# A change to a kernel

A Trainium2 kernel in raw Bass. Each change is traced through the code before it is run; then its result is given, and at the end why.

## The inputs

From the reference program:

~~~python
kernel_name = 'mk_gnn_resnorm_d4_gnn_r8_8d980d'
~~~

The reference program's inputs, by name, type and shape:

~~~text
x: float32 [6250, 128]
src: int32 [106250]
dst: int32 [106250]
edge_attr_128: float32 [106250, 128]
L0_gnn_Wq: float32 [128, 128]
L0_gnn_Wk: float32 [128, 128]
L0_gnn_Wv: float32 [128, 128]
L0_gnn_Wnode: float32 [128, 128]
L0_gnn_Wedge: float32 [8, 128]
L0_gnn_Wgate: float32 [8, 128]
L1_gnn_W: float32 [128, 128]
L1_gnn_att_src: float32 [4, 32]
L1_gnn_att_dst: float32 [4, 32]
L2_gnn_W_src: float32 [128, 128]
L2_gnn_W_dst: float32 [128, 128]
L2_gnn_att: float32 [4, 32]
L2_gnn_bias: float32 [128]
L2_gnn_bn_gamma: float32 [128]
L2_gnn_bn_beta: float32 [128]
L3_gnn_Wq: float32 [64, 128]
L3_gnn_bq: float32 [64]
L3_gnn_Wk: float32 [64, 128]
L3_gnn_bk: float32 [64]
L3_gnn_Wv: float32 [64, 128]
L3_gnn_bv: float32 [64]
~~~

## The kernel

This version passes the check below. Parts that the changes do not touch are left out, as marked.

~~~python
from contextlib import ExitStack
import concourse.bass as bass
from concourse import mybir
F32 = mybir.dt.float32
BF16 = mybir.dt.bfloat16
I32 = mybir.dt.int32
ALU = mybir.AluOpType
ACT = mybir.ActivationFunctionType
X_AXIS = mybir.AxisListType.X
P = 128
N = 6250
E = 106250
F = 128
# ... lines 14 to 16 left out
GT = 7
NG = T // GT
SLOTS = 8
RING = 8
BATCH = 2
QS = RING // BATCH
BJ = BATCH * SLOTS
BUCKETS = 64
BLK = 250
# ... lines 26 to 51 left out
def build(nc, x, src, dst, edge_attr, w, out):
    ctx = ExitStack()
    with ctx:
        c = Core()
        c.nc = nc
        def sb(name, shape, dt=F32, where=ctx):
            return where.enter_context(nc.sbuf_tensor(name, shape, dt))
        def sem(name, where=ctx):
            return where.enter_context(nc.semaphore(name))
        c.sb, c.sem = sb, sem
# ... lines 62 to 67 left out
        c.edge_gate = dram("edge_gate", [E + SLOTS, 16])
# ... lines 69 to 77 left out
        c.K = sb("K", [P, T, KW])
        c.O = sb("O", [P, T * O_W])
        c.M = sb("M", [P, T, 8])
# ... lines 81 to 87 left out
        c.slot = sb("slot", [P, SLOTS])
        c.diag = sb("diag", [P, P])
        c.ident = sb("ident", [P, P])
        c.ones = sb("ones", [P, P])
        c.valid = sb("valid", [P, P])
        c.eps = sb("eps", [P, 1])
        c.pos = sb("pos", [P, T], I32)
        c.pass_sems = ([sem(f"rec{u}") for u in range(QS)], sem("batch"), sem("lg"), sem("ex"), sem("weighed"), sem("acc"), sem("taken"), sem("here"))
        c.project_sems = tuple(Signal(sem("p_" + n)) for n in ("summed", "rooted", "scaled", "normed", "turned", "copied", "mm", "st",
                                                               "kept", "rows", "folded", "x", "scored"))
        c.table_sems = [Signal(sem(f"p_out{i}")) for i in range(2)]
        c.y_out = sem("y_out")
        c.stored = [sem(f"stored{q}") for q in range(QS)]
        constants(c)
        prepare(c)
        load_weights(c)
        first_tables(c)
# ... lines 105 to 115 left out
def constants(c):
    nc = c.nc
    iota_done, made = c.sem("iota_done"), c.sem("const_made")
    with nc.Block() as block:
        @block.gpsimd
        def _(pool):
            nc.gpsimd.iota(c.slot[:], pattern=[[1, SLOTS]], base=0, channel_multiplier=0,
                           allow_small_or_imprecise_dtypes=True)
            nc.gpsimd.iota(c.diag[:], pattern=[[1, P]], base=0, channel_multiplier=-1,
                           allow_small_or_imprecise_dtypes=True).then_inc(iota_done, 1)
        @block.vector
        def _(dve):
# ... lines 128 to 133 left out
            nc.vector.tensor_scalar(c.ident[:], c.diag[:], 0.0, None, ALU.is_equal)
# ... lines 135 to 144 left out
def prepare(c):
    nc, w, sem = c.nc, c.w, c.sem
    with ExitStack() as local:
        sb = lambda n, s, d=F32: c.sb(n, s, d, local)
        ps = lambda n, s: local.enter_context(nc.psum_tensor(n, s, F32))
# ... lines 150 to 173 left out
        rows = sb("rows", [P, 2, GT, BLK], I32)
        node_done, blk_done, rows_used = sem("node_done"), sem("blk_done"), sem("rows_used")
        rows_in = [sem(f"rows_in{i}") for i in range(2)]
        B, CH = BUCKETS, BUCKETS * T // CHUNKS
# ... lines 178 to 185 left out
        hot = sb("hot", [P, B, T], BF16)
# ... lines 187 to 204 left out
        LW = LIST_W
# ... lines 206 to 211 left out
        item = sb("item", [P, LW])
# ... lines 213 to 215 left out
        base = sb("base", [P, LW])
# ... lines 217 to 219 left out
        nb_f = sb("nb", [1, 1])
        nb_i = sb("nbi", [1, 1], I32)
        before = sb("before", [P, P])
# ... lines 223 to 225 left out
        tr, dj_done, bcast, meta_done, meta_out, rows_done, rows_sum = (
# ... lines 227 to 241 left out
        with nc.Block() as block:
            @block.sync
            def _(sp):
# ... lines 245 to 250 left out
                sp.dma_start(heads[:], c.samples_d.to_broadcast([P, NBLK])).then_inc(heads_in, 16)
# ... lines 252 to 255 left out
                sp.dma_start(c.edge_gate[E:E + SLOTS, :].rearrange("(o a) b -> o (a b)", o=1), zeros[:]).then_inc(pads, 16)
# ... lines 257 to 265 left out
            def _(pe):
# ... lines 267 to 283 left out
                def rows_before():
                    pe.wait_ge(rows_done, 1)
# ... lines 286 to 318 left out
            def _(act):
                act.wait_ge(w_ready, 1)
                nc.scalar.copy(w_egT[:], pT[0][:, 0, 0:16])
                nc.scalar.copy(featT[:, 0, 0, 0:E_TAIL], pT[0][:, 1, 0:E_TAIL]).then_inc(w_t, 1)
# ... lines 323 to 336 left out
                for i in range(ESTEPS):
                    for q, (a, b) in enumerate(((0, 4), (4, 8), (8, ER))):
# ... lines 339 to 341 left out
                        nc.scalar.copy(featT[:, i % 2, a:b, :], pT[q][:, 0:b - a, :]).then_inc(tr_copied, 1)
# ... lines 343 to 415 left out
            def _(dve):
# ... lines 417 to 551 left out
                last.then_inc(rows_done, 1)
# ... lines 553 to 599 left out
def held(c, eng):
    eng.sem_inc(c.passed, 1)
# ... lines 602 to 616 left out
TABLE_W = [2 * F + 1, F + 4, F + 4, 64 + F]
def load_weights(c):
# ... lines 619 to 625 left out
    c.bkq = c.sb("bkq", [P, F])
    w_in, turned = c.sem("w_in"), c.sem("w_turned")
    with ExitStack() as local:
# ... lines 629 to 633 left out
        with nc.Block() as block:
            @block.sync
            def _(sp):
# ... lines 637 to 645 left out
                for to, of in ((att1[:, 0, :], flat(w["L1_gnn_att_src"])), (att1[:, 1, :], flat(w["L1_gnn_att_dst"])),
# ... lines 647 to 649 left out
                    sp.dma_start(to, of.to_broadcast(list(to.shape))).then_inc(w_in, 16)
# ... lines 651 to 674 left out
class Signal:
    def __init__(self, sem):
        self.sem, self.base = sem, 0
def first_tables(c):
    nc = c.nc
    R = TABLE_W[0]
    BANKS = 5
    with ExitStack() as local:
        sb = lambda n, s, d=F32: c.sb("ft_" + n, s, d, local)
        ps = lambda n, s: local.enter_context(nc.psum_tensor("ft_" + n, s, F32))
        xn = sb("xn", [P, T, F])
        xT = sb("xT", [P, 3, F])
        st = sb("st", [P, 2, GT, R])
        pX = [ps(f"pX{i}", [P, 512]) for i in range(2)]
        pW = [ps(f"pW{i}", [P, 512]) for i in range(BANKS)]
        x_in = [c.sem(f"ft_x{g}") for g in range(NG)]
        blank = c.sem("ft_blank")
        (_, _, _, _, turned, copied, mm_done, _, keys_done, rows_done, _, _, _) = c.project_sems
        tab_out = c.table_sems
        units = [(0, t) for t in range(T)] + [(1, t) for t in range(T)]
        with nc.Block() as block:
            @block.sync
            def _(sp):
# ... lines 698 to 702 left out
                sp.dma_start(xn[0:LAST, T - 1, :], c.x[(T - 1) * P:N, :]).then_inc(x_in[NG - 1], 16)
                for g in range(NG):
                    sp.wait_ge(rows_done.sem, (g + 1) * (GT + 1))
                    sp.dma_start(c.tab[0][g * GT * P:(g + 1) * GT * P, :].rearrange("(t p) r -> p t r", p=P),
                                 st[:, g % 2, :, :]).then_inc(tab_out[g % 2].sem, 16)
                for i in range(2):
                    sp.wait_ge(tab_out[i].sem, 16 * ((NG + 1 - i) // 2))
            @block.tensor
            def _(pe):
                def turn(u):
                    natural, t = units[u][0] == 0, units[u][1]
                    if natural and t % GT == 0:
                        pe.wait_ge(x_in[t // GT], 32 if t // GT == NG - 1 else 16)
# ... lines 716 to 719 left out
                for u, (kind, t) in enumerate(units):
# ... lines 721 to 723 left out
                    if u >= BANKS:
                        old_kind, old_t = units[u - BANKS]
                        if old_kind == 0:
                            pe.wait_ge(rows_done.sem, old_t + 2 + old_t // GT)
# ... lines 728 to 733 left out
            def _(act):
                for u in range(len(units)):
# ... lines 736 to 738 left out
                    nc.scalar.copy(xT[:, u % 3, :], pX[u % 2][:, 0:F]).then_inc(copied.sem, 1)
            @block.vector
            def _(dve):
                v = nc.vector
                v.memset(xn[:, T - 1, :], 0.0).then_inc(blank, 1)
                for u, (kind, t) in enumerate(units):
                    g = t // GT
                    if kind == 0 and t % GT == 0 and g >= 2:
                        dve.wait_ge(tab_out[g % 2].sem, 16 * (g // 2))
                    if kind == 0 and t % GT == 0:
                        v.tensor_copy(st[:].bitcast(I32)[:, g % 2, :, 2 * F], c.pos[:, g * GT:(g + 1) * GT]).then_inc(rows_done.sem, 1)
                    dve.wait_ge(mm_done.sem, u + 1)
                    if kind == 0:
                        v.tensor_copy(st[:, g % 2, t % GT, 0:2 * F], pW[u % BANKS][:, 0:2 * F]).then_inc(rows_done.sem, 1)
                    else:
                        v.tensor_copy(c.K[:, t, 0:F], pW[u % BANKS][:, 0:F]).then_inc(keys_done.sem, 1)
# ... lines 755 to 757 left out
    rows_done.base += T + NG
    for i in range(2):
        tab_out[i].base += 16 * ((NG + 1 - i) // 2)
def project(c, layer):
    nc = c.nc
    last = layer == 5
    R = 0 if last else TABLE_W[layer]
    col, width = PROJECTED.get(layer, (0, 0))
    products = width > 0
    tag = f"pr{layer}_"
    BANKS = 5
    with ExitStack() as local:
# ... lines 770 to 776 stand in the diff
        rstd = sb("rstd", [P, 2, GT])
        shift = sb("shift", [P, 2, GT])
        recip = sb("recip", [P, GT * 4])
        z = sb("z", [P, 2, GT, F]) if layer == 2 else None
        dots = sb("dots", [P, GT * 4])
        pX = [ps(f"pX{i}", [P, 512]) for i in range(2)] if products else None
        pW = [ps(f"pW{i}", [P, 512]) for i in range(BANKS)] if products else None
        (summed, rooted, scaled, normed, turned, copied, mm_done, st_done, kept, rows_done, folded, x_out, scored) = c.project_sems
        tab_out = c.table_sems
        O4 = sums_view(c, 4)
        with nc.Block() as block:
# ... lines 788 to 796 left out
            else:
                @block.sync
                def _(sp):
                    def rows_of(g, a, b):
                        return c.tab[layer][g * GT * P:(g + 1) * GT * P, a:b].rearrange("(t p) r -> p t r", p=P)
                    for g in range(NG):
                        if layer == 3:
# ... lines 804 to 813 stand in the diff
                        sp.wait_ge(x_out.sem, x_out.base + 16 * NG)
            if products:
                @block.tensor
                def _(pe):
                    def turn(t):
# ... lines 819 to 823 left out
                    for t in range(T):
# ... lines 825 to 827 left out
                        if t >= BANKS:
                            if layer == 3:
                                pe.wait_ge(rows_done.sem, rows_done.base + t - BANKS + 1)
                            else:
                                pe.wait_ge(kept.sem, kept.base + t - BANKS + 1)
                        nc.tensor.matmul(pW[t % BANKS][:, 0:width], xT[:, t % 3, :], c.wt[:, col:col + width],
                                         start=True, stop=True).then_inc(mm_done.sem, 1)
            if layer in (1, 2):
                @block.gpsimd
                def _(pool):
                    for g in range(NG):
                        o = O4[:, g * GT:(g + 1) * GT, :].rearrange("p t (h w) -> p t h w", h=4)
                        pool.wait_ge(st_done.sem, st_done.base + (g + 1) * GT)
                        if layer == 2:
# ... lines 842 to 854 stand in the diff
                def root(g):
                    act.wait_ge(summed.sem, summed.base + g + 1)
                    nc.scalar.activation(rstd[:, g % 2, :], mv[:, g % 2, :, 1], ACT.Sqrt, bias=c.eps[:]).then_inc(rooted.sem, 1)
# ... lines 858 to 863 left out
                def turned_tile(t):
                    act.wait_ge(turned.sem, turned.base + t + 1)
                    if t >= 3:
                        act.wait_ge(mm_done.sem, mm_done.base + t - 2)
# ... lines 868 to 879 stand in the diff
                for g in range(NG):
                    for k in range(GT):
                        t = g * GT + k
                        if products:
                            turned_tile(t)
                            if layer != 3 and t >= 1:
                                table_row(t - 1)
                        if k == 1 and g + 2 < NG:
                            root(g + 2)
                    if g + 2 < NG:
                        norm(g + 2)
                if layer in (1, 2):
                    table_row(T - 1)
            @block.vector
            def _(dve):
                v = nc.vector
                def sums(g):
                    a, b = g * GT, (g + 1) * GT
                    x = c.X[:, a:b, :]
                    if layer == 2:
# ... lines 900 to 904 left out
                        v.tensor_tensor(tmp[:].rearrange("p t (h d) -> p (t h) d", h=4), o[:, :, 0:F // 4],
                                        recip[:].unsqueeze(2).to_broadcast([P, GT * 4, F // 4]), ALU.mult)
                        dve.drain()
                    if layer == 3:
                        v.tensor_tensor(tmp[:], c.K[:, a:b, 0:F], over_tiles(c.gamma[:], [P, GT, F]), ALU.mult)
# ... lines 910 to 914 left out
                    if layer == 5:
                        o = c.K[:, a:b, :]
# ... lines 917 to 927 left out
                    if layer in (2, 3):
# ... lines 929 to 936 left out
                def scales(g):
                    dve.wait_ge(rooted.sem, rooted.base + g + 1)
                    v.reciprocal(rstd[:, g % 2, :], rstd[:, g % 2, :])
                    dve.drain()
                    v.scalar_tensor_tensor(shift[:, g % 2, :], mv[:, g % 2, :, 0], -1.0, rstd[:, g % 2, :], ALU.mult, ALU.mult
# ... lines 942 to 949 stand in the diff
                            dve.wait_ge(mm_done.sem, mm_done.base + t + 1)
                        else:
                            dve.wait_ge(st_done.sem, st_done.base + t + 1)
                        if layer == 1:
                            v.tensor_copy(c.K[:, t, F:F + 4], W[:, F + 4:F + 8]).then_inc(kept.sem, 1)
                        elif layer == 2:
# ... lines 956 to 966 stand in the diff
                        v.tensor_reduce(dots[:], z[:, g % 2, :, :].rearrange("p t (h d) -> p (t h) d", h=4), X_AXIS, ALU.add)
                        dve.drain()
                        v.tensor_tensor(M, M, dots[:].rearrange("p (t h) -> p t h", h=4), ALU.add)
                    else:
                        dve.drain()
                        v.scalar_tensor_tensor(M, M, 0.2, M, ALU.mult, ALU.max)
                    dve.drain().then_inc(folded.sem, 1)
# ... lines 974 to 976 left out
                for g in range(NG):
                    if g + 2 < NG:
                        sums(g + 2)
# ... lines 980 to 985 stand in the diff
    if products:
        for s in (turned, copied, mm_done):
            s.base += T
        for i in range(2):
            tab_out[i].base += 16 * ((NG + 1 - i) // 2)
    if layer in (1, 2):
        st_done.base += T
        kept.base += T
        rows_done.base += NG
        folded.base += NG
    if layer == 3:
        rows_done.base += T
        x_out.base += 16 * NG
def over_tiles(a, dims):
    return a.unsqueeze(1).to_broadcast(dims)
def flat_rows(c):
    return c.O[:, 0:T * F].rearrange("p (t f) -> p t f", f=F)
def node_product(c):
    nc = c.nc
    with ExitStack() as local:
        ps = lambda n, s: local.enter_context(nc.psum_tensor(n, s, F32))
# ... lines 1007 to 1009 left out
        pW = [ps(f"cW{i}", [P, 4, P]) for i in range(4)]
        staged, taken = c.sem("c0_staged"), c.sem("c0_taken")
        turned, copied, mm_done = c.project_sems[4:7]
        H, D = 8, F // 8
        with nc.Block() as block:
            @block.vector
            def _(dve):
# ... lines 1017 to 1023 left out
                def stage(g):
                    a, b = g * GT * H, (g + 1) * GT * H
                    v.tensor_tensor(og[:, g % 2, :, :].rearrange("p t (h d) -> p (t h) d", h=H), o[:, a:b, 0:D],
                                    r[:, a:b].unsqueeze(2).to_broadcast([P, GT * H, D]), ALU.mult).then_inc(staged, 1)
                def take(g):
                    for h, (a, b) in enumerate(((0, 4), (4, GT))):
                        x = c.X[:, g * GT + a:g * GT + b, :]
                        dve.wait_ge(mm_done.sem, mm_done.base + g * GT + b)
                        v.tensor_tensor(x, x, pW[(2 * g + h) % 4][:, 0:b - a, :], ALU.add).then_inc(taken, 1)
# ... lines 1033 to 1058 left out
            def _(act):
                for n in range(T):
# ... lines 1061 to 1063 left out
                    nc.scalar.copy(oT[:, n % 2, :], pX[n % 2][:, 0:F]).then_inc(copied.sem, 1)
    for s in (turned, copied, mm_done):
        s.base += T
def batch_statistics(c):
    nc = c.nc
    full = [P, T, F]
    with ExitStack() as local:
        mean = c.sb("mean", [P, F], F32, local)
# ... lines 1072 to 1074 left out
        rows_done, summed, centred, squared, var_sum, rooted = (
            c.sem("c2_" + n) for n in ("rows", "sum", "cen", "sq", "var", "root"))
        cuts = [0, 16, 32, T]
        with nc.Block() as block:
            @block.vector
            def _(dve):
                v = nc.vector
                H, D = 4, F // 4
# ... lines 1083 to 1088 left out
                for a, b in zip(cuts, cuts[1:]):
# ... lines 1090 to 1093 left out
                    v.tensor_tensor(k, k, over_tiles(c.bias[:], [P, b - a, F]), ALU.add).then_inc(rows_done, 1)
# ... lines 1095 to 1097 left out
                for a, b in zip(cuts, cuts[1:]):
                    v.tensor_tensor(c.K[:, a:b, 0:F], c.K[:, a:b, 0:F], over_tiles(mean[:], [P, b - a, F]), ALU.subtract).then_inc(centred, 1)
# ... lines 1100 to 1115 left out
            def _(act):
                sq = flat_rows(c)
                for n, (a, b) in enumerate(zip(cuts, cuts[1:])):
                    act.wait_ge(centred, n + 1)
                    nc.scalar.activation(sq[:, a:b, :], c.K[:, a:b, 0:F], ACT.Square).then_inc(squared, 1)
# ... lines 1121 to 1123 left out
TABLE = {"L0": 0, "L1": 1, "L2": 2, "L3a": 3}
PASSES = ["L0", "L1", "L2", "L3a"]
# ... lines 1126 to 1129 left out
def edge_pass(c, kind):
    nc = c.nc
    H, tab = HEADS[kind], c.tab[TABLE[kind]]
    R = TABLE_W[TABLE[kind]]
    D = F // H
    tag = kind + "_"
    grand = kind == "L3a"
    rows_at = F if kind == "L0" else 0
    W = 4 * F if grand else F + H
    with ExitStack() as local:
        sb = lambda n, s, d=F32: c.sb(tag + n, s, d, local)
# ... lines 1141 to 1146 left out
        wrow = sb("wrow", [P, BATCH, SLOTS, W])
        lg = sb("lg", [P, QS, BJ + BATCH, H])
        ps = lambda n, s: local.enter_context(nc.psum_tensor(tag + n, s, F32))
# ... lines 1150 to 1155 left out
        ex_copied = c.sem(tag + "exc") if grand else None
# ... lines 1157 to 1166 left out
        rows_out = [c.sem(tag + f"wo{q}") for q in range(QS)] if grand else None
# ... lines 1168 to 1172 left out
        low_done, low_turned, low_copied = (c.sem(tag + n) if spread else None for n in ("low", "lowt", "lowc"))
# ... lines 1174 to 1176 left out
        rec_in, batch_done, lg_done, ex_done, w_done, acc_done, taken, here = c.pass_sems
# ... lines 1178 to 1182 left out
        act_w_done = c.sem(tag + "aw") if grand else None
# ... lines 1184 to 1203 left out
        with nc.Block() as block:
            @block.sync
            def _(sp):
                nb = body_count(c, sp)
                kept = kept_count(c, sp) if grand else None
# ... lines 1209 to 1217 left out
                def arrived(b, q):
# ... lines 1219 to 1222 left out
                    sp.sem_inc(here, 1)
# ... lines 1224 to 1272 left out
            def _(act):
# ... lines 1274 to 1281 left out
                with act.Fori(0, nb) as b:
                    for q in range(QS):
# ... lines 1284 to 1296 left out
                        if spread:
                            act.wait_ge(low_turned, b * QS + (q + 1))
                            act.wait_ge(stored[q], (b + nb * n_store) * 16 + 16)
                            nc.scalar.copy(low_b[:, q, :], turned_low[0:BJ, 0:P]).then_inc(low_copied, 1)
# ... lines 1301 to 1320 left out
            def _(pe):
# ... lines 1322 to 1324 left out
                with pe.Fori(0, nb) as b:
                    for u in range(RING):
                        if spread and u % BATCH == 0:
                            pe.wait_ge(low_done, b * QS + (u // BATCH + 1))
# ... lines 1329 to 1339 left out
            def _(dve):
# ... lines 1341 to 1350 left out
                def item(i):
                    return slice(i * SLOTS, (i + 1) * SLOTS)
# ... lines 1353 to 1356 left out
                def arrive(b, q):
# ... lines 1358 to 1362 left out
                    dve.wait_ge(here, (b + nb * n_pass) * QS + (q + 1))
# ... lines 1364 to 1367 left out
                def logits(b, q):
# ... lines 1369 to 1385 left out
                    elif kind == "L1":
                        v.tensor_scalar(low_i[:], rec[:, q, 0:BJ], P - 1, None, ALU.bitwise_and)
                        dve.drain()
                        v.tensor_copy(low_f[:, q, :], low_i[:]).then_inc(low_done, 1)
# ... lines 1390 to 1418 left out
                    for i in range(BATCH):
                        M = at(c.M, q, i, H)
# ... lines 1421 to 1423 left out
                        last = v.tensor_tensor(lg[:, q, item(i), 0:H], l[:, item(i), :], over(mnew[:, i, :]), ALU.subtract)
# ... lines 1425 to 1439 left out
                def weigh(b, q, i, following=None):
                    x = got[:, q, item(i), rows_at:rows_at + F]
                    to = wrow[:, i, :, :]
                    ei = ex[:, q % 2, item(i), 0:H]
                    if grand:
                        n = H - on_act
                        v.tensor_tensor(to[:, :, 0:n * F].rearrange("p j (h f) -> p j h f", h=n), x.unsqueeze(2).to_broadcast([P, SLOTS, n, F]),
                                        ei[:, :, 0:n].unsqueeze(3).to_broadcast([P, SLOTS, n, F]), ALU.mult).then_inc(w_done, 1)
# ... lines 1448 to 1454 left out
                    else:
# ... lines 1456 to 1458 left out
                        v.tensor_tensor(parts[:, :, :, 0:D], x.rearrange("p j (h d) -> p j h d", h=H),
                                        a.unsqueeze(3).to_broadcast([P, SLOTS, H, D]), ALU.mult).then_inc(w_done, 1)
# ... lines 1461 to 1464 left out
                def add_up(b, q, i, after=None):
# ... lines 1466 to 1473 left out
                    v.tensor_tensor(o, o, acc[i][:, 0:W].rearrange("p (h d) -> p h d", h=H), ALU.add).then_inc(taken, 1)
# ... lines 1475 to 1492 left out
                def add_rows(b, q):
                    keys(q, F)
                    for i in range(BATCH):
                        last = v.tensor_tensor(prod[:, item(i), :], got[:, q, item(i), 0:F], over(kp[:, i, :]), ALU.add)
# ... lines 1497 to 1509 left out
                def body(b, again):
                    for q in range(QS):
# ... lines 1512 to 1520 left out
                        else:
                            if again:
                                held(c, dve)
# ... lines 1524 to 1526 left out
                                load_tiles(b, 1)
                            logits(b, q)
# ... lines 1529 to 1535 stand in the diff
                add_up(nb - 1, QS - 1, 0)
                add_up(nb - 1, QS - 1, 1)
def scale_pass(c):
    nc = c.nc
    H, W = 4, F + 2
    FILLS = 4 * 16
    with ExitStack() as local:
        sb = lambda n, s, d=F32: c.sb("sc_" + n, s, d, local)
        ps = lambda n, s: local.enter_context(nc.psum_tensor("sc_" + n, s, F32))
# ... lines 1545 to 1547 left out
        rows = sb("rows", [P, QS, BJ, F])
        low = sb("low", [P, QS, BJ * P], BF16)
        lane = sb("lane", [P, 1])
        tile_no = sb("tile_no", [P, T])
        hot_low = sb("hot_low", [P, 2, BJ * P], BF16)
# ... lines 1553 to 1555 left out
        picked = sb("picked", [P, BJ, T])
        tmp = sb("tmp", [P, 2, GT, F])
        w = sb("w", [P, T])
        rest = sb("rest", [P, 2, T])
        parts = sb("parts", [P, 3, T], BF16)
        lg = sb("lg", [P, 2, BJ, H])
# ... lines 1562 to 1569 stand in the diff
        sem = lambda n: c.sem("sc_" + n)
        rows_in = [sem(f"rows{q}") for q in range(QS)]
        got = [sem(f"got{q}") for q in range(QS)]
        dve_step, act_step = sem("dve_step"), sem("act_step")
        zeroed, low_done, high_in, off_done, high_done, looked, picked_done = (sem(n) for n in ("zeroed", "low", "high_in", "off", "high", "looked", "picked"))
        here, batch_done, lg_done, ex_done, weighed, acc_done, taken, _ = c.pass_sems
        passes = len(PASSES)
        maskf = rec[:].bitcast(F32)
        O = flat_rows(c)
        def item(i):
            return slice(i * SLOTS, (i + 1) * SLOTS)
        with nc.Block() as block:
            @block.sync
            def _(sp):
                nb, kept = body_count(c, sp), kept_count(c, sp)
                def fill(b, q, saved):
                    s = b * QS + q
                    row = lambda a: a[bass.ds(s, 1), :, :].rearrange("o p c -> (o p) c")
                    sp.dma_start(meta[:, q, :], c.meta_d[bass.ds(s, 1), :]).then_inc(here[q], 16)
                    sp.dma_start(rec[:, q, :], row(c.rec_d)).then_inc(here[q], 16)
                    sp.dma_start(low[:, q, :], c.low_d[bass.ds(s, 1), :].to_broadcast([P, BJ * P])).then_inc(here[q], 16)
                    sp.dma_start(raw[:, q, :, :].rearrange("p j h -> p (j h)"), row(c.logit_d)).then_inc(here[q], 16)
                    if saved:
                        sp.dma_start(rows[:, q, :, :].rearrange("p j f -> p (j f)"), row(c.rows_d)).then_inc(rows_in[q], 16)
                for q in range(QS):
                    fill(0, q, True)
                with sp.Fori(1, kept) as b:
                    for q in range(QS):
                        sp.wait_ge(batch_done, (b + nb * passes) * QS + (q + 1))
                        fill(b, q, True)
                with sp.If(kept < nb):
                    with sp.Fori(kept, nb) as b:
                        for q in range(QS):
                            sp.wait_ge(batch_done, (b + nb * passes) * QS + (q + 1))
                            fill(b, q, False)
            @block.gpsimd
            def _(pool):
                nc.gpsimd.iota(tile_no[:], pattern=[[1, T]], base=0, channel_multiplier=0, allow_small_or_imprecise_dtypes=True).then_inc(zeroed, 1)
                nc.gpsimd.memset(c.K[:], 0.0).then_inc(zeroed, 1)
                nb, kept = body_count(c, pool), kept_count(c, pool)
                def gather(n, b, q):
                    pool.wait_ge(here[q], nb * (32 * passes) + b * FILLS + FILLS)
                    held(c, pool)
                    for j in range(BJ):
                        pool.indirect_dma_start(out=rows[:, q, j, :], out_offset=None, in_=c.tab[3],
                                                in_offset=bass.IndirectOffsetOnAxis(ap=rec[:, q, j:j + 1], axis=0)).then_inc(got[q], 16)
                    pool.wait_ge(got[q], n * (16 * BJ) + 16 * BJ)
                    held(c, pool)
                    pool.sem_inc(rows_in[q], 16)
                more = more_count(c, pool)
                with pool.If(more > 0):
                    with pool.Fori(0, more) as n:
                        for q in range(QS):
                            gather(n, n + kept, q)
            @block.scalar
            def _(act):
                for g in range(NG):
                    act.wait_ge(dve_step, g + 1)
                    nc.scalar.activation(tmp[:, g % 2, :, :], tmp[:, g % 2, :, :], ACT.Square).then_inc(act_step, 1)
                act.wait_ge(dve_step, NG + 1)
                nc.scalar.activation(w[:], w[:], ACT.Sqrt).then_inc(act_step, 1)
                act.wait_ge(dve_step, NG + 2)
# ... lines 1632 to 1634 left out
                with act.Fori(0, nb) as b:
                    for q in range(QS):
                        act.wait_ge(lg_done, (b + nb * passes) * QS + (q + 1))
                        nc.scalar.activation(ex[:, q % 2, :, :], lg[:, q % 2, :, :], ACT.Exp).then_inc(ex_done, 1)
                        act.wait_ge(high_in, b * QS + (q + 1))
                        act.wait_ge(picked_done, b * QS + (q + 1))
                        for j in range(BJ):
                            away = nc.scalar.activation(hot_high[:, q % 2, j, :], tile_no[:], ACT.Abs, bias=minus_high[:, q % 2, j:j + 1])
                        away.then_inc(off_done, 1)
                        act.wait_ge(off_done, b * QS + (q + 1))
                        nc.scalar.activation(hot_high[:, q % 2, :, :], hot_high[:, q % 2, :, :], ACT.Relu, bias=c.ones[:, 0:1], scale=-1.0).then_inc(high_done, 1)
            @block.tensor
            def _(pe):
                nb = body_count(c, pe)
                def look(b, q):
                    pe.wait_ge(low_done, b * QS + (q + 1))
                    pe.wait_ge(picked_done, b * QS + (q + 1))
                    for j in range(BJ):
                        n = j % SLOTS * T
                        for k in range(3):
                            mm = nc.tensor.matmul(found[q % 2][j // SLOTS][:, n:n + T], hot_low[:, q % 2, j * P:(j + 1) * P], parts[:, k, :],
                                                  start=k == 0, stop=k == 2)
                    mm.then_inc(looked, 1)
                def add_slots(b, q):
                    for i in range(BATCH):
                        pe.wait_ge(weighed, (b + nb * passes) * RING + (BATCH + q * BATCH + i + 1))
                        pe.wait_ge(taken, (b + nb * passes) * RING + (BATCH + q * BATCH + i + 1))
                        for j in range(SLOTS):
                            mm = nc.tensor.matmul(acc[q % 2][i][:, 0:W], c.ident[:], wrow[:, q % 2, i, j, :],
                                                  start=j == 0, stop=j == SLOTS - 1)
# ... lines 1665 to 1673 left out
                with pe.Fori(1, nb) as b:
                    body(b, True)
                add_slots(nb - 1, QS - 1)
            @block.vector
            def _(dve):
                v = nc.vector
                dve.sem_inc(picked_done, 2)
                dve.sem_inc(taken, 2 * BATCH)
                dve.sem_inc(weighed, BATCH)
                v.tensor_scalar(lane[:], c.diag[:, 0:1], -1.0, None, ALU.mult)
                def diff(g):
                    a, b = g * GT, (g + 1) * GT
                    v.tensor_tensor(tmp[:, g % 2, :, :], O[:, a:b, :], c.X[:, a:b, :], ALU.subtract).then_inc(dve_step, 1)
                diff(0)
                for g in range(NG):
                    if g + 1 < NG:
# ... lines 1690 to 1693 left out
                    v.tensor_reduce(w[:, g * GT:(g + 1) * GT], tmp[:, g % 2, :, :], X_AXIS, ALU.add)
                    dve.drain()
                dve.sem_inc(dve_step, 1)
                dve.wait_ge(act_step, NG + 1)
                v.reciprocal(w[:], w[:]).then_inc(dve_step, 1)
                dve.wait_ge(act_step, NG + 2)
# ... lines 1700 to 1702 left out
                dve.drain()
                v.tensor_copy(parts[:, 1, :], rest[:, 0, :])
                dve.drain()
                v.tensor_tensor(rest[:, 1, :], rest[:, 0, :], parts[:, 1, :], ALU.subtract)
                dve.drain()
                v.tensor_copy(parts[:, 2, :], rest[:, 1, :])
                dve.drain()
                dve.wait_ge(zeroed, 2)
                nb = body_count(c, dve)
                tiles = {}
                def at(a, q, i, n):
                    return a[:, bass.ds(tiles[q][i], 1), 0:n].rearrange("p a f -> p (a f)")
                def over(ap):
                    return ap.unsqueeze(1).to_broadcast([P, SLOTS, ap.shape[1]])
                def load_tiles(b, q):
                    dve.wait_ge(here[q], nb * (32 * passes) + b * FILLS + FILLS)
                    held(c, dve)
                    tiles[q] = two_tiles(c, dve, meta[0:1, q, 7:8])
                def arrive(b, q):
                    v.tensor_scalar(high_i[:, q % 2, :], rec[:, q, 0:BJ], 7, None, ALU.logical_shift_right)
                    dve.drain()
                    v.scalar_tensor_tensor(minus_high[:, q % 2, :], high_i[:, q % 2, :], -1.0, maskf[:, q, MASK_AT:MASK_AT + BJ], ALU.mult, ALU.add).then_inc(high_in, 1)
                    v.tensor_scalar(hot_low[:, q % 2, :], low[:, q, :], lane[:, 0:1], None, ALU.is_equal).then_inc(low_done, 1)
                    for i in range(BATCH):
                        last = v.tensor_tensor(lg[:, q % 2, item(i), :], raw[:, q, item(i), :], over(at(c.M, q, i, H)), ALU.subtract)
                    last.then_inc(lg_done, 1)
                def weigh(b, q, following=None):
                    dve.wait_ge(looked, b * QS + (q + 1))
                    dve.wait_ge(high_done, b * QS + (q + 1))
                    for i in range(BATCH):
# ... lines 1733 to 1739 stand in the diff
                    for i in range(BATCH):
                        v.tensor_tensor(share[:, item(i), :], ex[:, q % 2, item(i), :], over(at(c.rs, q, i, H)), ALU.mult)
# ... lines 1742 to 1754 stand in the diff
                def add_up(b, q):
                    for i in range(BATCH):
                        o = at(c.K, q, i, W)
                        dve.wait_ge(acc_done, (b + nb * passes) * RING + (RING + q * BATCH + i + 1))
                        v.tensor_tensor(o, o, acc[q % 2][i][:, 0:W], ALU.add).then_inc(taken, 1)
# ... lines 1760 to 1782 left out
                with dve.Fori(1, nb) as b:
# ... lines 1784 to 1803 left out
~~~

## The check

Each version is built for the chip and then run in the instruction-level simulator with its race detector on. The run must end, and the outputs must be finite and agree with the reference within bounds. A version can fail by a data race, a semaphore race, a deadlock, NaN or inf, wrong values, a read of memory that it has not written, or a refusal by the build. The simulator fills memory that was never written with NaN and refuses most reads of bytes that still belong to an earlier tile.

## Change 1, to the kernel above

~~~diff
--- before.py
+++ after.py
@@ -770,7 +770,7 @@
         sb = lambda n, s, d=F32: c.sb(tag + n, s, d, local)
         ps = lambda n, s: local.enter_context(nc.psum_tensor(tag + n, s, F32))
         xT = sb("xT", [P, 3, F])
-        st = sb("st", [P, 2, GT, R if layer in (1, 2) else 64]) if products else None
+        st = sb("st", [P, 3, GT, R if layer in (1, 2) else 64]) if products else None
         tmp = sb("tmp", [P, GT, F])
         stats = sb("stats", [P, 2, GT, 6])
         mv = sb("mv", [P, 2, GT, 2])
@@ -804,10 +804,10 @@
                             sp.wait_ge(normed.sem, normed.base + (g + 1) * GT)
                             sp.dma_start(rows_of(g, 0, F), c.X[:, g * GT:(g + 1) * GT, :]).then_inc(x_out.sem, 16)
                             sp.wait_ge(rows_done.sem, rows_done.base + (g + 1) * GT)
-                            sp.dma_start(rows_of(g, F, R), st[:, g % 2, :, :]).then_inc(tab_out[g % 2].sem, 16)
+                            sp.dma_start(rows_of(g, F, R), st[:, g % 3, :, :]).then_inc(tab_out[g % 2].sem, 16)
                         else:
                             sp.wait_ge(st_done.sem, st_done.base + (g + 1) * GT)
-                            sp.dma_start(rows_of(g, 0, R), st[:, g % 2, :, :]).then_inc(tab_out[g % 2].sem, 16)
+                            sp.dma_start(rows_of(g, 0, R), st[:, g % 3, :, :]).then_inc(tab_out[g % 2].sem, 16)
                     for i in range(2):
                         sp.wait_ge(tab_out[i].sem, tab_out[i].base + 16 * ((NG + 1 - i) // 2))
                     if layer == 3:
@@ -842,13 +842,13 @@
                             pool.wait_ge(kept.sem, kept.base + (g + 1) * GT)
                             if g >= 2:
                                 pool.wait_ge(folded.sem, folded.base + g - 1)
-                            nc.gpsimd.tensor_tensor(z[:, g % 2, :, :], st[:, g % 2, :, 0:F], c.K[:, g * GT:(g + 1) * GT, 0:F], ALU.add)
+                            nc.gpsimd.tensor_tensor(z[:, g % 2, :, :], st[:, g % 3, :, 0:F], c.K[:, g * GT:(g + 1) * GT, 0:F], ALU.add)
                             pool.drain()
                             nc.gpsimd.tensor_scalar(z[:, g % 2, :, :], z[:, g % 2, :, :], 0.0, None, ALU.max)
                             pool.drain()
                             nc.gpsimd.tensor_tensor(z[:, g % 2, :, :], z[:, g % 2, :, :], over_tiles(c.att2_relu[:], [P, GT, F]), ALU.mult).then_inc(scored.sem, 1)
                         nc.gpsimd.memset(o[:, :, :, F // 4], 1.0)
-                        nc.gpsimd.tensor_copy(o[:, :, :, 0:F // 4], st[:, g % 2, :, 0:F].rearrange("p t (h d) -> p t h d", h=4)
+                        nc.gpsimd.tensor_copy(o[:, :, :, 0:F // 4], st[:, g % 3, :, 0:F].rearrange("p t (h d) -> p t h d", h=4)
                                               ).then_inc(rows_done.sem, 1)
             @block.scalar
             def _(act):
@@ -868,12 +868,12 @@
                     nc.scalar.copy(xT[:, t % 3, :], pX[t % 2][:, 0:F]).then_inc(copied.sem, 1)
                 def table_row(t):
                     g = t // GT
-                    if t % GT == 0 and g >= 2:
-                        act.wait_ge(tab_out[g % 2].sem, tab_out[g % 2].base + 16 * (g // 2))
-                        act.wait_ge(rows_done.sem, rows_done.base + g - 1)
-                        act.wait_ge(folded.sem, folded.base + g - 1)
+                    if t % GT == 0 and g >= 3:
+                        act.wait_ge(tab_out[(g - 1) % 2].sem, tab_out[(g - 1) % 2].base + 16 * ((g - 1) // 2))
+                        act.wait_ge(rows_done.sem, rows_done.base + g - 2)
+                        act.wait_ge(folded.sem, folded.base + g - 2)
                     act.wait_ge(mm_done.sem, mm_done.base + t + 1)
-                    nc.scalar.copy(st[:, g % 2, t % GT, :], pW[t % BANKS][:, 0:R]).then_inc(st_done.sem, 1)
+                    nc.scalar.copy(st[:, g % 3, t % GT, :], pW[t % BANKS][:, 0:R]).then_inc(st_done.sem, 1)
                 for g in range(2):
                     root(g)
                     norm(g)
@@ -942,8 +942,8 @@
                                            ).then_inc(scaled.sem, 1)
                 def rows(g):
                     a, b = g * GT, (g + 1) * GT
-                    if layer == 3 and g >= 2:
-                        dve.wait_ge(tab_out[g % 2].sem, tab_out[g % 2].base + 16 * (g // 2))
+                    if layer == 3 and g >= 3:
+                        dve.wait_ge(tab_out[(g - 1) % 2].sem, tab_out[(g - 1) % 2].base + 16 * ((g - 1) // 2))
                     for t in range(a, b):
                         W = pW[t % BANKS]
                         if layer == 3:
@@ -956,11 +956,11 @@
                             v.tensor_copy(c.K[:, t, :], W[:, R:R + F + 4]).then_inc(kept.sem, 1)
                         else:
                             v.tensor_tensor(c.K[:, t, 0:64], W[:, 64:F], c.bkq[:, 64:F], ALU.add)
-                            v.tensor_tensor(st[:, g % 2, t - a, :], W[:, 0:64], c.bkq[:, 0:64], ALU.add).then_inc(rows_done.sem, 1)
-                    if layer == 3:
-                        return
-                    dve.drain()
-                    M, of_dst, of_src = c.M[:, a:b, 0:4], c.K[:, a:b, F:F + 4], st[:, g % 2, :, F:F + 4]
+                            v.tensor_tensor(st[:, g % 3, t - a, :], W[:, 0:64], c.bkq[:, 0:64], ALU.add).then_inc(rows_done.sem, 1)
+                def fold(g):
+                    a, b = g * GT, (g + 1) * GT
+                    dve.drain()
+                    M, of_dst, of_src = c.M[:, a:b, 0:4], c.K[:, a:b, F:F + 4], st[:, g % 3, :, F:F + 4]
                     v.tensor_tensor(M, of_src, of_dst, ALU.add)
                     if layer == 2:
                         dve.wait_ge(scored.sem, scored.base + g + 1)
@@ -980,6 +980,10 @@
                         scales(g + 2)
                     if products:
                         rows(g)
+                    if layer in (1, 2) and g >= 1:
+                        fold(g - 1)
+                if layer in (1, 2):
+                    fold(NG - 1)
     for s in (summed, rooted, scaled):
         s.base += NG
     normed.base += T
@@ -1529,7 +1533,7 @@
                             if again:
                                 add_up(b - 1, QS - 1, 0, tiles[QS - 1][1])
                 body(0, False)
-                with dve.Fori(1, nb) as b:
+                with nc.Fori(1, nb, engines=[dve.engine], hint_back_edge=grand) as b:
                     body(b, True)
                 old_tiles()
                 finish(nb - 1, QS - 1)
@@ -1562,8 +1566,6 @@
         ex = sb("ex", [P, 2, BJ, H])
         share = sb("share", [P, BJ, H])
         mean = sb("mean", [P, BJ])
-        of_col = sb("of_col", [P, BJ])
-        watt = sb("watt", [P, BJ])
         wrow = sb("wrow", [P, 2, BATCH, SLOTS, W])
         found = [[ps(f"found{s}{i}", [P, 512]) for i in range(BATCH)] for s in range(2)]
         acc = [[ps(f"acc{s}{i}", [P, 512]) for i in range(BATCH)] for s in range(2)]
@@ -1733,7 +1735,9 @@
                         v.tensor_tensor(picked[:, item(i), :], found[q % 2][i][:, 0:SLOTS * T].rearrange("p (j t) -> p j t", t=T),
                                         hot_high[:, q % 2, item(i), :], ALU.mult)
                     dve.drain().then_inc(picked_done, 1)
-                    v.tensor_reduce(of_col[:], picked[:], X_AXIS, ALU.add)
+                    rows_to = wrow[:, q % 2, :, :, :].rearrange("p i j w -> p (i j) w")
+                    of_col, watt = rows_to[:, :, F], rows_to[:, :, F + 1]
+                    v.tensor_reduce(of_col, picked[:], X_AXIS, ALU.add)
                     dve.wait_ge(ex_done, (b + nb * passes) * QS + (q + 1))
                     dve.wait_ge(rows_in[q], b * 16 + 16)
                     held(c, dve)
@@ -1742,13 +1746,10 @@
                     dve.drain()
                     v.tensor_reduce(mean[:], share[:], X_AXIS, ALU.add)
                     dve.drain()
-                    v.tensor_tensor(watt[:], mean[:], of_col[:], ALU.mult)
+                    v.tensor_tensor(watt, mean[:], of_col, ALU.mult)
                     dve.drain()
                     for i in range(BATCH):
-                        to = wrow[:, q % 2, i, :, :]
-                        v.tensor_copy(to[:, :, F], of_col[:, item(i)])
-                        v.tensor_copy(to[:, :, F + 1], watt[:, item(i)])
-                        v.tensor_tensor(to[:, :, 0:F], rows[:, q, item(i), :], watt[:, item(i)].unsqueeze(2).to_broadcast([P, SLOTS, F]),
+                        v.tensor_tensor(rows_to[:, item(i), 0:F], rows[:, q, item(i), :], watt[:, item(i)].unsqueeze(2).to_broadcast([P, SLOTS, F]),
                                         ALU.mult).then_inc(weighed, 1)
                     if following:
                         load_tiles(*following)
~~~

### Trace

1. The hunks, in order.
 - `project`: `st` goes from 2 to 3 slots.
 - The sync DMAs read `st[:, g % 3]` but still increment `tab_out[g % 2]`.
 - Pool reads `st[:, g % 3]` for `z` and for `o`.
 - `table_row`: waits start at g >= 3, on `tab_out[(g - 1) % 2]` with 16*((g-1)//2), and on `rows_done` and `folded` with g-2. It writes slot g % 3.
 - `rows`: the layer 3 wait is changed in the same way.
 - The tail of `rows` becomes `fold(g)`, called one group late and once after the loop.
 - `edge_pass`: the Vector loop becomes `nc.Fori(..., engines=[dve.engine], hint_back_edge=grand)`.
 - `scale_pass`: `of_col` and `watt` become columns F and F+1 of `wrow[:, q % 2]`, and the two copies go.

2. Sizes: N = 6250 and P = 128 give T = 49, so with GT = 7, NG = 7. One more `st` slot costs 7*132*4 = 3696 bytes per partition in layers 1 and 2, and 7*64*4 = 1792 in layer 3. The total cannot be formed because allocations such as `KW` and `O_W` are left out. The growth is small.

3. Does the new count name the right DMA? Slot g % 3 was last used by group g-3, whose parity is that of g-1. Groups of that parity up to g-3 number (g-3)//2 + 1 = (g-1)//2.
 - g = 3: `tab_out[0]` >= 16, for group 0.
 - g = 4: `tab_out[1]` >= 16, for group 1.
 - g = 5: `tab_out[0]` >= 32, for groups 0 and 2.
 - g = 6: `tab_out[1]` >= 32, for groups 1 and 3.

 As plain totals the numbers are right.

4. Can another DMA supply those counts? At g = 3, tile 21, Activation has already issued `table_row(20)`, and that copy takes `st_done` to base + 21. The sync engine at g = 2 waits only for `st_done.base + (g + 1) * GT`, which is base + 21, and then issues group 2's DMA with `.then_inc(tab_out[g % 2].sem, 16)`, which is `tab_out[0]`. That can happen before Activation's wait `tab_out[0] >= base + 16` is met. Sync waits for no completion between group 0 and group 2, as no such line stands in its loop. Groups 0 and 2 can therefore both be in flight on `tab_out[0]` while the wait asks for 16.

5. Does queue order save this? The Trainium skill's DMA page says that completion is not FIFO per issuing engine, and that two DMAs in flight on one semaphore can meet a threshold with the later one's early engine increments. Both DMAs come from the sync queue, so issue order does not prove that group 0 has finished reading slot 0. Sixteen may be made of part of group 0's increments and part of group 2's.

6. Does another wait close it? `table_row(21)` also waits for `rows_done` >= base + 1 and `folded` >= base + 1. These come from Pool's `tensor_copy` on group 0 and the Vector engine's fold of group 0. Neither engine waits for a table DMA before incrementing. `mm_done` is from the PE, which waits on `kept`. Nothing orders group 0's store before the overwrite.

7. How did the earlier version avoid this? With g % 2, the wait before group g was on `tab_out[g % 2]`, last raised by group g-2. Group g's DMA needed `st_done` from copies after that wait, so only one DMA per semaphore was pending, g-4 having been waited for at g-2. Three slots over two semaphores lose that. g = 4 repeats the fault with groups 1 and 3; g = 5 with 2 and 4.

8. Layer 3: at g = 3 the Vector engine waits `tab_out[0]` >= base + 16. It has finished `rows(2)`, so `rows_done` is base + 21, and sync needs `normed` for group 2 and `rows_done` >= base + 21 to issue group 2. Both can be met before that wait passes. The same overlap arises.

9. Does `fold` deadlock or read stale slots? `fold(g-1)` follows `rows(g)`. Activation at group g needs `folded` >= g-2, which is fold(g-3), run after rows(g-2); rows(g-2) needs only `st_done` of group g-2. At g = 6 it needs fold(3), after rows(4). Pool in layer 2 at g needs fold(g-2), which follows rows(g-1). `fold(g)` needs `scored` >= g+1, and Pool gives that once `kept` covers rows(g). There is no cycle. The last, `fold(6)`, runs after the loop, so `folded` reaches 7 = NG, matching its base step.

10. Is `fold`'s slot still valid? fold(g-1) reads slot (g-1) % 3, next written by group g+2, which waits for `folded` >= g, that is, fold(g-1). The `folded` wait closes this. Pool's reads are held by `rows_done` >= g-2 likewise.

11. `nc.Fori(1, nb, engines=[dve.engine], hint_back_edge=grand)`: same bounds, and the body is unchanged. The Trainium skill does not say how this builder call behaves, so nothing is concluded from it.

12. `scale_pass`: the view `p (i j) w` merges i (stride 8*W) and j (stride W), giving [P, 16, 130]. `of_col` is [P, 16] fp32 at step 130. The SBUF operands are legal for the Vector engine. The writer of column F is the `tensor_reduce`; drains follow before `watt` reads it, and another stands before the row multiply.

13. Are columns F and F+1 overwritten while the PE still reads the slot? The writes now come before the `ex_done` and `rows_in` waits, where the copies came after. Those come from Activation and from the DMAs or Pool, so they carry no PE release except indirectly. The `looked` wait from the PE still stands first. The order of `look` and `add_slots` in the PE body, and of `add_up`, is in left-out lines, so whether the earlier position matters is not settled here. `weighed` is incremented by the multiply after the drained columns, so the PE reads them written.

14. Weighing: the first fault met is the wait of step 4 in `project`, layer 1, g = 3. It is a threshold that increments of two in-flight DMAs can meet. The possible overwrite of `st` slot 0 under group 0's store is its consequence, a data race by the same lack of order. Step 13 comes later in the program. The forecast is a semaphore race, reported at the `tab_out` wait.

Verdict before the run: it fails with a semaphore race (chance of passing: 9 in 100).

### Result

The version failed with a semaphore race.

~~~text
SemaphoreRace: SP (I-8546) increments semaphore 125:p_out0 from 80 to 96 and is not ordered after Activation (I-9031)'s wait for it >= 80, which can be met by SP (I-8542) (incremented it to 80) and also by this update: on hardware the wait may pass after either.
~~~

## Trying a fix

Step 4 found this race. The 80 is base 64 from `first_tables` plus group 0's 16 (SP I-8542); 96 is group 2's (I-8546); Activation I-9031 is `table_row(21)`'s wait. SP must see group g-2's store complete before issuing group g's; this needs no new semaphore. Step 8's layer 3 needs the same.

~~~diff
--- before.py
+++ after.py
@@ -805,7 +805,11 @@
                             sp.dma_start(rows_of(g, 0, F), c.X[:, g * GT:(g + 1) * GT, :]).then_inc(x_out.sem, 16)
                             sp.wait_ge(rows_done.sem, rows_done.base + (g + 1) * GT)
+                            if g >= 2:
+                                sp.wait_ge(tab_out[g % 2].sem, tab_out[g % 2].base + 16 * (g // 2))
                             sp.dma_start(rows_of(g, F, R), st[:, g % 3, :, :]).then_inc(tab_out[g % 2].sem, 16)
                         else:
                             sp.wait_ge(st_done.sem, st_done.base + (g + 1) * GT)
+                            if g >= 2:
+                                sp.wait_ge(tab_out[g % 2].sem, tab_out[g % 2].base + 16 * (g // 2))
                             sp.dma_start(rows_of(g, 0, R), st[:, g % 3, :, :]).then_inc(tab_out[g % 2].sem, 16)
                     for i in range(2):
~~~

Group g then adds to its semaphore only after groups of its parity up to g-2 have landed, so its increment is ordered after those that the slot wait counts. The added waits concern SP's own earlier stores, so they bring no cycle, and the final counts and bases stay. Three slots remain and no memory is added. The main risk is a hidden second fault, likely in `scale_pass`, where `wrow` columns are written earlier and the PE order is left out. Chance of passing: 87 in 100.

The patched version passed the check.

The run confirms that the race on `tab_out` is gone in the simulator; the patched version was not run on a chip. The patch cures the fault in layers 1, 2 and 3 and keeps three slots, but gives up overlap of same-parity stores. In layer 3 the new wait can also hold back the next `c.X` store. "SP must see" overstates: a third semaphore would also separate the counts. No hunk was tested alone.

## Why change 1 failed

The rule that the message reports as broken: for a wait for at least a count, an increment that a wait did not count, but that could meet it in place of one that it counted, has to be ordered after that wait, or after the increments that it counted. Before the change the first held: the wait for group g-2's store stood before group g was written, so before group g's store. The patch supplies the second.

A chip can be harmed: the DMA page of the Trainium skill reports stale data when two DMAs in flight share a semaphore. Here slot 0 could be overwritten while group 0's store still reads it (not run).

The trace in hindsight. The forecast before the first run was right, by the real cause. Steps 3 to 5 decided it, and step 14 placed it in layer 1, which the message's numbers confirm.

Step 13 is false in "The writes now come before the `ex_done` and `rows_in` waits": only column F's `tensor_reduce(of_col, ...)` moved ahead of them. Column F+1's write, `v.tensor_tensor(watt, mean[:], of_col, ALU.mult)`, still follows both.

Step 13's doubt rested on left-out lines. The patched version leaves those columns, step 11's `nc.Fori` and the space of step 2 as the change made them, and it passed the check, so none of them fails there.

To carry over. When the number of slots in a ring of DMA-read buffers changes, or a wait that frees a slot moves, list for each wait the DMAs on its semaphore that can already have been issued. One that the wait does not count must be ordered after the wait or after the DMAs that it counts. Two ways to get this are a semaphore for each slot, with the slot's wait before its next write, and a wait in the issuing engine for the earlier DMA on that semaphore before it issues the next.
